# A change to a kernel

A Trainium2 kernel in raw Bass. Each change is traced through the code before it is run; then its result is given, and at the end why.

## The kernel

This version passes the check below. Parts that the changes do not touch are left out, as marked.

~~~python
from contextlib import ExitStack
import numpy as np
import concourse.bass as bass
from concourse import mybir
F32 = mybir.dt.float32
F32R = mybir.dt.float32r
ALU = mybir.AluOpType
ACT = mybir.ActivationFunctionType
AX_X = mybir.AxisListType.X
C = 64
PATCH = 16
SIDE = 14
TOK = SIDE * SIDE
CH = TOK // 2
G = 4
# ... lines 16 to 21 stand in the diff
HCH = 2 * EXPERTS
LH, LR, LD = 8, 4, 32
KEEP = TOK // 2 - 1
EPS = 1e-5
POOL_NORMS = "m3"
LN = {"a": 3, "m": 4, "3": 3, "4": 3, "5": 3, "6": 3}
POW = {n: 3 if n in POOL_NORMS else 2 for n in LN}
DEPTH1 = 3
DEPTH = 5
def at_least(eng, sem, value):
    if isinstance(value, int) and value <= 0:
        return
    eng.wait_ge(sem, value)
def wait_apart(eng, waits, sem, value):
    at_least(eng, sem, value)
    if not isinstance(value, int):
        eng.sem_inc(waits, 1)
class Links:
    def __init__(self, eng, sem, j, n):
        self.eng, self.sem, self.base, self.n, self.k = eng, sem, j * n, n, 0
    def mark(self, ins):
        self.k += 1
        ins.then_inc(self.sem, 1)
    def wait(self):
        self.eng.wait_ge(self.sem, self.base + self.k)
    def link(self, ins):
        self.mark(ins)
# ... lines 49 to 51 left out
def run_lagged(eng, pairs, depth, body):
    for i in range(depth + 2):
        body(i, lambda lag, i=i: i - lag >= 0)
    with eng.Fori(depth + 2, pairs) as i:
        body(i, lambda lag: True)
    for i in range(pairs, pairs + depth):
        body(i, lambda lag, i=i: i - lag < pairs)
def vit_tower(nc, a, out):
    B = a["x"].shape[0]
    NP = B // 2
    with ExitStack() as ctx:
        def sb(name, shape, dt=F32):
            return ctx.enter_context(nc.sbuf_tensor(name, shape, dt))
        def sem(name):
            return ctx.enter_context(nc.semaphore(name))
        bank = [ctx.enter_context(nc.psum_tensor(f"bank{i}", [128, 512], F32)) for i in range(8)]
        v_dram = nc.dram_tensor("v_scratch", (NP, 2, C, TOK), F32, kind="Internal").ap()
        ctx_dram = nc.dram_tensor("ctx_scratch", (NP, 2, TOK, HEADS * C), F32, kind="Internal").ap()
        ident = sb("ident", [128, 128])
        ident2 = sb("ident2", [128, C])
        pick = sb("pick", [C, EP, 2, C])
        pick_r = sb("pick_r", [C, EP, 2 * C], F32R)
        tie_tok = sb("tie_tok", [CH, 2, TOK])
# ... lines 75 to 81 stand in the diff
        wo_t = sb("wo_t", [128, 4, C])
        wg_hi, wg_lo = sb("wg_hi", [128, EXPERTS], F32R), sb("wg_lo", [128, EXPERTS], F32R)
        w1_hi = sb("w1_hi", [128, HCH, 128], F32R)
        w1_lo = sb("w1_lo", [128, HCH, 128], F32R)
        w2_t = sb("w2_t", [128, EP, 2, 128])
        wqk_hi, wqk_lo = sb("wqk_hi", [128, 64], F32R), sb("wqk_lo", [128, 64], F32R)
        wxa = sb("wxa", [128, 2, C + 1])
        wx_dup = sb("wx_dup", [128, 2, 2 * C])
        bdq, bdk = sb("bdq", [128, 2, 32]), sb("bdk", [128, 2, 32])
        bdv = sb("bdv", [128, 128])
        vt = sb("vt", [128, 2, C + 1])
        u_w = sb("u_w", [C + 1, LH, C])
        q_bias = sb("q_bias", [CH, 32])
# ... lines 95 to 101 stand in the diff
        tok_b = sb("tok_b", [128, 1])
        g1_dup, g2_dup = sb("g1_dup", [128, 1]), sb("g2_dup", [128, 1])
        g1_aug = sb("g1_aug", [C + 1, 1])
        ln1b, ln2b = sb("ln1b", [C, 1]), sb("ln2b", [C, 1])
        bx_c = sb("bx_c", [128, 2])
        mb1_c, fb1_c = sb("mb1_c", [128, 2]), sb("fb1_c", [128, 2])
        b1_c = sb("b1_c", [128, HCH])
        b2_c = sb("b2_c", [128, EP])
        bg_b = sb("bg_b", [CH, EXPERTS])
        bo_b, mb2_b, fb2_b = sb("bo_b", [CH, C]), sb("mb2_b", [CH, C]), sb("fb2_b", [CH, C])
        br_b = sb("br_b", [CH, 1])
        wk_dup = sb("wk_dup", [C, 128])
        wv_n, wg_n = sb("wv_n", [C, 2 * C]), sb("wg_n", [EXPERTS, 2 * C])
        wx_n = sb("wx_n", [C, 256])
        wo1_n = sb("wo1_n", [128, 2, C])
        q1_n, k1_n, v1_n = sb("q1_n", [128, LR]), sb("k1_n", [128, LR]), sb("v1_n", [128, LD])
# ... lines 118 to 124 stand in the diff
        mv = {n: sb(f"mv_{n}", [CH, G, 2]) for n in NORMS}
        ve = {n: sb(f"ve_{n}", [CH, G]) for n in NORMS}
        rstd = {n: sb(f"rstd_{n}", [CH, G]) for n in NORMS}
        y_a = sb("y_a", [CH, G, 2, C])
        x_a = sb("x_a", [128, PAIR], F32R)
        v_lin = sb("v_lin", [C, 2, TOK])
        v_tok = sb("v_tok", [CH, 2, 2, C])
        g_hi = [sb(f"g_hi{m}", [128, HEADS, TOK], F32R) for m in range(2)]
        g_lo = [sb(f"g_lo{m}", [128, HEADS, TOK], F32R) for m in range(2)]
        nmax = [sb(f"nmax{c}", [CH, HEADS]) for c in range(2)]
        psum_ = [sb(f"psums{c}", [CH, HEADS]) for c in range(2)]
        rsum = [sb(f"rsum{c}", [CH, HEADS]) for c in range(2)]
        prob = [sb(f"prob{c}", [128, HEADS * TOK]) for c in range(2)]
        prob_t = [sb(f"prob_t{c}", [128, 2 * HEADS * CH]) for c in range(2)]
# ... lines 139 to 144 stand in the diff
        wq_n = prob[1][0:C, 0:2 * HEADS * C].rearrange("p (n c) -> p n c", n=HEADS)
        wo_n = prob_t[0][0:C, 0:512]
        gs = sb("gs", [CH, G, EXPERTS])
        above = sb("above", [CH, G, EXPERTS, EXPERTS])
        tied = sb("tied", [CH, G, EXPERTS, EXPERTS])
        rank_e = sb("rank_e", [CH, G, EXPERTS])
        gmax = sb("gmax", [CH, G])
        gexp = sb("gexp", [CH, G, EXPERTS])
        gsum = sb("gsum", [CH, G])
        comb = sb("comb", [CH, G, EXPERTS])
        comb2 = sb("comb2", [CH, G, C])
        comb_t = sb("comb_t", [C, PAIR], F32R)
        comb_b = prob[0][:, :].rearrange("p (q t) -> p q t", q=EP)
        prod = prob[1][:, :].rearrange("p (q t) -> p q t", q=EP)
        x_parts = g_lo[1][:, :, :].rearrange("p n t -> p (n t)")
        x_m, x_l1, x_l2, x_l3 = (x_parts[:, k * PAIR:(k + 1) * PAIR] for k in range(4))
        turned = prob_t[0][0:CH, 0:3 * G * 2 * C].rearrange("p (k g d c) -> p k g d c", k=3, g=G, d=2)
        y_m, y_2, x4 = (turned[:, k] for k in range(3))
        tie_w = prob_t[1][0:CH, 0:G * TOK].rearrange("p (g t) -> p g t", g=G)
        w_b = prob_t[1][0:CH, G * TOK:G * TOK + PAIR]
# ... lines 165 to 173 stand in the diff
        k_t = sb("k_t", [CH, G, 32])
        ql = sb("ql", [CH, G * LH, LR])
        qmax = sb("qmax", [CH, G * LH])
        q_t = sb("q_t", [C, 2, CH])
# ... lines 178 to 184 stand in the diff
        S = {}
        def sems(names):
            for n in names.split():
                S[n] = sem(n)
# ... lines 189 to 198 stand in the diff
             "l1_qts l1_g l1_gs l1_m l1_ms l1_mt l1_mts l1_attn l1_fx l1_x3b l1_zero")
        sems("l2_xt l2_hi l2_split l2_ff l2_gelu l2_out l2_h4 l2_base")
# ... lines 201 to 206 stand in the diff
                 "wx", "bfull", "wqk", "qb", "kb", "vt", "u0", "u1", "u2", "u3", "b1m"]
        idx = {n: k for k, n in enumerate(SETUP)}
        def sbank(name):
            return bank[idx[name] % 8]
        def g_cols(g):
            c, m = g // 2, g % 2
            return slice(m * TOK + c * CH, m * TOK + (c + 1) * CH)
        N_FIRST = 13
        def weight_loads():
            col = lambda v: v.rearrange("(p a) -> p a", a=1)
            L = []
            L.append((wtok_n, a["L0_tok_W"]))
            for k in range(2):
                w = slice(k * C, (k + 1) * C)
                L.append((wq_n[:, :, w], a["L0_attn_Wq"].rearrange("(n o) c -> o n c", n=HEADS)))
                L.append((wv_n[:, w], a["L0_attn_Wv"]))
                L.append((wg_n[:, w], a["L0_ffn_Wg"]))
                L.append((w1_n[:, :, w], a["L0_ffn_W1"].rearrange("e (k p) c -> p (e k) c", k=2)))
                L.append((wk_dup[:, k * C:(k + 1) * C], a["L0_attn_Wk"]))
            L.append((wo_n, a["L0_attn_Wo"]))
# ... lines 227 to 242 left out
            L.append((ln2b[:, :], col(a["L1_attn_ln2_b"])))
            for i in range(4):
                r = slice(LD * i, LD * (i + 1))
                L.append((q1_n[r, :], a["L1_attn_Wq"]))
                L.append((k1_n[r, :], a["L1_attn_Wk"]))
                L.append((v1_n[r, :], a["L1_attn_Wv"]))
            L.append((wo1_n[:, :, :], a["L1_attn_Wo"].rearrange("(k p) o -> p k o", k=2)))
            L.append((bo_b[:, :], a["L1_attn_bo"].partition_broadcast(CH)))
            L.append((mb1_c[:, :], a["L1_attn_b1"].rearrange("(k p) -> p k", k=2)))
            L.append((m2_w[:, :, :], a["L1_attn_W2"].rearrange("(k p) o -> p k o", k=2)))
            L.append((mb2_b[:, :], a["L1_attn_b2"].partition_broadcast(CH)))
            L.append((fb1_c[:, :], a["L1_ffn_b1"].rearrange("(k p) -> p k", k=2)))
            L.append((f2_w[:, :, :], a["L1_ffn_w2"].rearrange("(k p) o -> p k o", k=2)))
            L.append((fb2_b[:, :], a["L1_ffn_b2"].partition_broadcast(CH)))
            L.append((br_b[:, :], a["L1_ffn_br"].partition_broadcast(CH)))
            return L
        N_LOADS = len(weight_loads())
        block = ctx.enter_context(nc.Block())
        @block.sync
        def _(sp):
            with nc.allow_non_contiguous_dma(reason="bias vectors, a few kB in all"):
# ... lines 264 to 277 stand in the diff
                sp.dma_start(ctx_dram[j, m, c * CH:(c + 1) * CH, :], ctx_sb[c][:, :]).then_inc(ctx_wr[c], 16)
            def read_ctx(j, m):
                for c in range(2):
                    wait_apart(sp, S["sp_waits"], ctx_wr[c], 16 * (2 * j + m + 1))
                wait_apart(sp, S["sp_waits"], S["wo_ready"], j)
                src = ctx_dram[j, m].rearrange("s n -> (s n)").rearrange("(k p t) -> p k t", k=4, t=TOK)
                sp.dma_start(ctx_r[m][:, :, :], src).then_inc(ctx_ld[m], 16)
            def write_v(j):
                wait_apart(sp, S["sp_waits"], S["v_stored"], j + 1)
                sp.dma_start(v_dram[j].rearrange("m o s -> o m s"), v_lin[:, :, :]).then_inc(S["v_written"], 16)
            def read_v(j, m):
                wait_apart(sp, S["sp_waits"], S["v_written"], 16 * (j + 1))
                wait_apart(sp, S["sp_waits"], S["pv_ready"], 4 * j - 2 + 2 * m)
                src = v_dram[j, m].rearrange("o s -> (o s)").rearrange("(k p d) -> p k d", k=2, d=C)
                sp.dma_start(v_tok[:, m, :, :], src).then_inc(v_ld[m], 16)
            def body1(i, live):
                def at(lag, step, *args):
                    if live(lag):
                        step(i - lag, *args)
                at(3, write_ctx, 1)
                at(2, write_v)
                at(3, read_ctx, 0)
                at(2, read_v, 0)
                at(3, write_ctx, 2)
                at(3, write_ctx, 3)
                at(2, read_v, 1)
                at(3, read_ctx, 1)
                at(0, load_x)
                at(2, write_ctx, 0)
            run_lagged(sp, NP, DEPTH1, body1)
            with sp.Fori(0, NP) as j:
                sp.wait_ge(S["l3_fin"], j + 1)
                for c in range(2):
                    dst = out.rearrange("(j m) (c p) d -> j c p m d", m=2, c=2)[j, c]
                    sp.dma_start(dst, o_sb[:, 2 * c:2 * c + 2, :]).then_inc(S["l3_stored"], 16)
            sp.wait_ge(S["l3_stored"], 32 * NP)
        @block.gpsimd
        def _(pool):
            k = 0
            for t, v in ((ident, 0.0), (ident2, 0.0), (tie_tok, 1.0), (tie_exp, 1.0), (half, -0.5), (eps, EPS), (pick, 0.0)):
                nc.gpsimd.memset(t[:], v).then_inc(S["consts_ready"], 1)
                k += 1
            pool.wait_ge(S["consts_ready"], k)
            nc.gpsimd.affine_select(out=ident[:], in_=ident[:], compare_op=ALU.not_equal, fill=1.0, base=0,
                                    pattern=[[-1, 128]], channel_multiplier=1).then_inc(S["consts_ready"], 1)
            nc.gpsimd.affine_select(out=tie_tok[:], in_=tie_tok[:], compare_op=ALU.is_gt, fill=0.0, base=0,
                                    pattern=[[CH, 2], [-1, TOK]], channel_multiplier=1).then_inc(S["consts_ready"], 1)
            nc.gpsimd.affine_select(out=tie_exp[:], in_=tie_exp[:], compare_op=ALU.is_gt, fill=0.0, base=0,
                                    pattern=[[1, 8], [-1, 8]], channel_multiplier=0).then_inc(S["consts_ready"], 1)
            for k, base in ((10, 0), (12, -C)):
                pool.wait_ge(S["consts_ready"], k)
                nc.gpsimd.affine_select(out=pick[:], in_=pick[:], compare_op=ALU.not_equal, fill=1.0,
                                        base=base // 2, pattern=[[-2, EP], [-1, 2], [0, C]],
                                        channel_multiplier=1).then_inc(S["consts_ready"], 1)
                nc.gpsimd.affine_select(out=ident2[:], in_=ident2[:], compare_op=ALU.not_equal, fill=1.0, base=base,
                                        pattern=[[-1, C]], channel_multiplier=1).then_inc(S["consts_ready"], 1)
            def rstd_pow(j, n):
                pool.wait_ge(S[f"ln_{n}"], LN[n] * j + 2)
                at_least(pool, S[f"pow_{n}"], POW[n] * j)
                nc.gpsimd.tensor_tensor(ve[n][:, :], mv[n][:, :, 1], eps[:, :], ALU.add).then_inc(S[f"pow_{n}"], 1)
                pool.wait_ge(S[f"pow_{n}"], POW[n] * j + 1)
                nc.gpsimd.tensor_tensor(rstd[n][:, :], ve[n][:, :], half[:, :], ALU.pow).then_inc(S[f"pow_{n}"], 1)
            def norm_apply(j, n):
                tt = nc.gpsimd.tensor_tensor
                scale = rstd[n][:, :].unsqueeze(2).to_broadcast([CH, G, C])
                pool.wait_ge(S[f"pow_{n}"], POW[n] * j + 2)
                if n == "3":
                    at_least(pool, S["l1_x3b"], j)
                    at_least(pool, S["ln_4"], LN["4"] * j)
                    dst = x3
                else:
                    at_least(pool, S["ln_m"], LN["m"] * j)
                    dst = centred
                tt(dst[:, :, :], h[:, j], mv[n][:, :, 0:1].to_broadcast([CH, G, C]),
                   ALU.subtract).then_inc(S[f"pow_{n}"], 1)
                pool.wait_ge(S[f"pow_{n}"], POW[n] * j + 3)
                if n == "3":
                    tt(x3[:, :, :], x3[:, :, :], scale, ALU.mult).then_inc(S["ln_3"], 1)
                else:
                    at_least(pool, S["xm_t"], j)
                    for k in range(2):
                        tt(y_m[:, :, k, :], centred[:, :, :], scale, ALU.mult).then_inc(S["ln_m"], 1)
            def finish_pair(j):
                pool.wait_ge(S["l3_mul"], j + 1)
# ... lines 362 to 369 stand in the diff
                nc.gpsimd.tensor_tensor(tied[:, :, :, :], tied[:, :, :, :],
                                        tie_exp[:, :, :].unsqueeze(1).to_broadcast([CH, G, EXPERTS, EXPERTS]),
                                        ALU.mult).then_inc(S["gate_rank"], 1)
                pool.wait_ge(S["gate_rank"], 2 * j + 1)
                nc.gpsimd.tensor_tensor(above[:, :, :, :], above[:, :, :, :], tied[:, :, :, :],
                                        ALU.add).then_inc(S["gate_rank"], 1)
            def sum_experts(j, ep):
                pool.wait_ge(S["prod_done"], EP * j + ep + 1)
                if ep > 1:
                    pool.wait_ge(S["prod_sum"], 3 * j + ep - 1)
                nc.gpsimd.tensor_tensor(prod[:, 0, :], prod[:, 0, :], prod[:, ep, :],
                                        ALU.add).then_inc(S["prod_sum"], 1)
            def base_mlp(j):
                pool.wait_ge(S["l1_fx"], j + 1)
                at_least(pool, S["l2_h4"], j)
                nc.gpsimd.tensor_tensor(base2[:, :, :], h[:, j], fx[:, :, :], ALU.add).then_inc(S["l2_base"], 1)
                pool.wait_ge(S["l2_base"], 2 * j + 1)
                nc.gpsimd.tensor_tensor(base2[:, :, :], base2[:, :, :],
                                        mb2_b[:, :].unsqueeze(1).to_broadcast([CH, G, C]),
                                        ALU.add).then_inc(S["l2_base"], 1)
# ... lines 390 to 393 left out
            def base_attn(j):
                pool.wait_ge(S["ln_3"], LN["3"] * (j + 1))
                at_least(pool, S["l1_fx"], j)
                nc.gpsimd.tensor_tensor(x3b[:, :, :], x3[:, :, :],
# ... lines 398 to 405 left out
            def body(i, live):
# ... lines 407 to 410 left out
                at(2, rstd_pow, "3")
                at(2, norm_apply, "3")
                at(4, rstd_pow, "6")
                at(2, rstd_pow, "4")
                at(3, rstd_pow, "5")
                at(0, rstd_pow, "m")
# ... lines 417 to 425 left out
            run_lagged(pool, NP, DEPTH, body)
        @block.tensor
        def _(pe):
            pe.wait_ge(S["w_first"], 16 * N_FIRST)
            pe.wait_ge(S["consts_ready"], 14)
            def begin(name, *needs):
                at_least(pe, S["setup_done"], idx[name] - 7)
                for n in needs:
                    pe.wait_ge(S["setup_done"], idx[n] + 1)
            def done(ins):
                ins.then_inc(S["setup_mm"], 1)
            def mm(o, l, r, start=True, stop=True):
                return nc.tensor.matmul(o, l, r, start=start, stop=stop)
            def flat(t):
                return t[:, :, :, :].rearrange("p g k c -> p g (k c)")
            w_view = wtok_n.rearrange("e (k q) -> e q k", q=PATCH)
# ... lines 442 to 447 left out
            for b in range(2):
                begin(f"a{b}")
                for k in range(4):
                    last = mm(sbank(f"a{b}")[:, k * 128:(k + 1) * 128], wq_n[:, 4 * b + k, :], wk_dup[:, :])
# ... lines 452 to 481 left out
            for k in range(2):
                last = mm(sbank("bfull")[:, k:k + 1], wx_n[:, k * 128:(k + 1) * 128], ln1b[:, :])
            done(last)
            begin("wqk", "wx", "bfull")
            for t, bd in enumerate((bdq, bdk)):
                for k in range(2):
                    last = mm(sbank("wqk")[:, t * 32:(t + 1) * 32], wx_dup[:, k, :], bd[:, k, :],
# ... lines 489 to 491 left out
            for k in range(2):
                last = mm(sbank("qb")[0:CH, 0:32], wxa[:, k, C:C + 1].to_broadcast([128, CH]), bdq[:, k, :],
                          start=(k == 0), stop=(k == 1))
            done(last)
            begin("kb")
            for k in range(2):
                last = mm(sbank("kb")[0:32, 0:1], bdk[:, k, :], wxa[:, k, C:C + 1], start=(k == 0), stop=(k == 1))
            done(last)
            begin("vt")
            for k in range(2):
                last = mm(sbank("vt")[:, k * (C + 1):(k + 1) * (C + 1)], bdv[:, :], wxa[:, k, :])
            done(last)
            for i in range(4):
                begin(f"u{i}", "vt")
                r = slice(LD * i, LD * (i + 1))
                for k in range(2):
                    last = mm(sbank(f"u{i}")[0:C + 1, k * C:(k + 1) * C], vt[r, k, :], wo1_n[r, k, :])
                done(last)
            begin("b1m")
            for k in range(2):
                last = mm(sbank("b1m")[:, k:k + 1], m1_n[0:C, k * 128:(k + 1) * 128], ln2b[:, :])
            done(last)
            pe.wait_ge(S["setup_done"], len(SETUP) + 1)
            def mm2(o, hi, lo, x):
                mm(o, hi, x, start=True, stop=False)
# ... lines 517 to 527 stand in the diff
                pe.wait_ge(S["tok_stored"], j + 1)
                for c in range(2):
                    last = nc.tensor.transpose(bank[0][0:CH, 256 + c * 128:256 + (c + 1) * 128],
                                               h_t[:, c * CH:(c + 1) * CH], ident[:, :])
                last.then_inc(S["h0_ready"], 1)
            def turn_norm(y, o, ln, j, ready):
                pe.wait_ge(S[ln], LN[ln[3:]] * (j + 1))
                for g in range(G):
                    last = nc.tensor.transpose(o[:, g_cols(g)], y[:, g, 0:2 * C], ident[0:CH, 0:CH])
                last.then_inc(S[ready], 1)
            def v_mm(j):
                pe.wait_ge(S["xt_split"], j + 1)
                mm2(bank[0][0:C, 0:PAIR], wv_hi[:, :], wv_lo[:, :], x_a[:, :]).then_inc(S["v_ready"], 1)
            def g_mm(j, s):
                m, k = s // 4, s % 4
                if s == 0:
                    pe.wait_ge(S["xt_split"], j + 1)
                at_least(pe, S["g_split"], 8 * j + s - 1)
                for n in (2 * k, 2 * k + 1):
                    w = slice(n * 128, (n + 1) * 128)
                    last = mm2(bank[2 + s % 2][:, (n % 2) * TOK:(n % 2 + 1) * TOK], a_hi[:, w], a_lo[:, w],
                               x_a[:, m * TOK:(m + 1) * TOK])
                last.then_inc(S["g_ready"], 1)
            def scores(j, u, k):
# ... lines 552 to 556 left out
                for n in (2 * k, 2 * k + 1):
                    r = slice(c * CH, (c + 1) * CH)
                    last = mm2(bank[4 + s % 2][0:CH, (n % 2) * TOK:(n % 2 + 1) * TOK], g_hi[m][:, n, r],
                               g_lo[m][:, n, r], x_a[:, m * TOK:(m + 1) * TOK])
# ... lines 561 to 573 left out
            def weigh_v(j, u, k):
# ... lines 575 to 582 left out
                for n in (2 * k, 2 * k + 1):
                    for tc in range(2):
                        last = mm(bank[7][0:CH, n * C:(n + 1) * C], pt[:, tc, n, :], v_tok[:, m, tc, :],
# ... lines 586 to 588 left out
            def out_proj(j, g):
                c, m = g // 2, g % 2
                if g == 0:
                    for mm_ in range(2):
                        pe.wait_ge(ctx_ld[mm_], 16 * (j + 1))
                    pe.wait_ge(S["exp_done"], min(16 * j + 31, 16 * NP) if isinstance(j, int) else 16 * j + 31)
                for k in range(4):
                    last = mm(bank[4][0:CH, g * C:(g + 1) * C], ctx_r[m][:, k, c * CH:(c + 1) * CH], wo_t[:, k, :],
# ... lines 597 to 599 left out
            def turn_a(j):
                turn_norm(flat(y_a), bank[0], "ln_a", j, "xt_ready")
# ... lines 602 to 676 left out
            run_lagged(pe, NP, DEPTH1, body1)
            def gate_mm(j):
                pe.wait_ge(S["xm_split"], j + 1)
                for g in range(G):
                    o = bank[4][0:CH, PAIR + g * EXPERTS:PAIR + (g + 1) * EXPERTS]
                    mm(o, x_m[:, g_cols(g)], wg_hi[:, :], start=True, stop=False)
                    last = mm(o, x_m[:, g_cols(g)], wg_lo[:, :], start=False, stop=True)
                last.then_inc(S["gate_ready"], 1)
            def turn_gate(j):
                wait_apart(pe, S["pe_waits"], S["gate_link"], GATE_LINKS * (j + 1))
# ... lines 687 to 689 left out
            def spread_gate(j, ep):
# ... lines 691 to 694 left out
                mm(bank[4][:, 0:PAIR], pick_r[:, ep, :], comb_t[:, :]).then_inc(S["cb_ready"], 1)
# ... lines 696 to 701 left out
            def ff2(j, ep):
# ... lines 703 to 706 left out
                for hc in range(2):
                    for r in range(2):
                        last = mm(bank[2 + ep % 2][r * C:(r + 1) * C, 0:PAIR], w2_t[:, ep, hc, r * C:(r + 1) * C],
                                  hid[:, ep % 2, 2 * r + hc, :], start=(hc == 0), stop=(hc == 1))
                last.then_inc(S["ff2_ready"], 1)
            def moe_out(j):
                pe.wait_ge(S["prod_sum"], 3 * j + 3)
                for g in range(G):
                    last = mm(bank[2][0:CH, g * C:(g + 1) * C], prod[:, 0, g_cols(g)], ident2[:, :])
# ... lines 716 to 719 left out
            def l1_q(j):
                pe.wait_ge(S["l1_kb"], j + 1)
                for g in range(G):
                    o = bank[5][0:CH, g * 32:(g + 1) * 32]
                    mm(o, x_l1[:, g_cols(g)], wqk_hi[:, 0:32], start=True, stop=False)
                    last = mm(o, x_l1[:, g_cols(g)], wqk_lo[:, 0:32], start=False, stop=True)
                last.then_inc(S["l1_q"], 1)
            def l1_kt(j):
                wait_apart(pe, S["pe_waits"], S["l1_klink"], KLINKS * (j + 1))
# ... lines 729 to 733 left out
            def l1_g(j):
                pe.wait_ge(S["l1_kts"], j + 1)
                for m in range(2):
                    for c in range(2):
                        last = mm(bank[5][0:C + 1, 256 + m * 32:256 + (m + 1) * 32], n3[:, 2 * c + m, C:2 * C + 1],
                                  k_t[:, 2 * c + m, :], start=(c == 0), stop=(c == 1))
                last.then_inc(S["l1_g"], 1)
            def l1_qt(j):
                pe.wait_ge(S["l1_gs"], j + 1)
                wait_apart(pe, S["pe_waits"], S["l1_qlink"], QLINKS * (j + 1))
# ... lines 744 to 746 left out
            def l1_m(j):
                for n in range(LH):
                    last = mm(bank[5][0:C, 320 + n * 8:320 + (n + 1) * 8], u_w[:, n, :],
                              kx[:, :, n * LR:(n + 1) * LR])
                last.then_inc(S["l1_m"], 1)
            def l1_mt(j):
                wait_apart(pe, S["pe_waits"], S["l1_ms"], j + 1)
                nc.tensor.transpose(bank[5][0:C, 384:384 + C], m_t[:, :, :, :].rearrange("p m n r -> p (m n r)"),
                                    ident[0:C, 0:C]).then_inc(S["l1_mt"], 1)
            def l1_attn(j):
                pe.wait_ge(S["l1_mts"], 2 * (j + 1))
                pe.wait_ge(S["l1_qts"], j + 1)
                for c in range(2):
                    last = mm(bank[5][0:CH, c * 128:(c + 1) * 128], q_t[:, c, :],
# ... lines 761 to 769 left out
            def mlp_out(j, b, gelu, hid_t, w, ready):
                pe.wait_ge(S[gelu], 2 * j + 2)
                for g in range(G):
                    for k in range(2):
                        last = mm(bank[b][0:CH, g * C:(g + 1) * C], hid_t[:, k, g_cols(g)], w[:, k, :],
# ... lines 775 to 779 left out
            def l3_wi(j):
                wait_apart(pe, S["pe_waits"], S["l3_wb"], j + 1)
# ... lines 782 to 849 left out
            pe.wait_ge(S["wo_added"], NP)
            run_lagged(pe, NP, DEPTH, body2)
        @block.scalar
        def _(act):
            with nc.allow_non_contiguous_dma(reason="bias vectors, a few kB in all"):
                for k, (dst, src) in enumerate(weight_loads()):
                    if k % 2 == 1:
                        act.dma_start(dst, src).then_inc(S["w_first" if k < N_FIRST else "w_loaded"], 16)
            act.wait_ge(S["w_loaded"], 16 * (N_LOADS - N_FIRST))
            def hi_part(j, dst, b, ready, hi, free, free_at):
                act.wait_ge(S[ready], j + 1)
                at_least(act, S[free], free_at)
                nc.scalar.activation(dst[:, :], bank[b][:, 0:PAIR], ACT.Copy).then_inc(S[hi], 1)
            def exps(j, u, k):
# ... lines 864 to 868 left out
                for n in (2 * k, 2 * k + 1):
                    last = nc.scalar.activation(prob[c][0:CH, n * TOK:(n + 1) * TOK],
                                                bank[4 + s % 2][0:CH, (n % 2) * TOK:(n % 2 + 1) * TOK], ACT.Exp,
# ... lines 872 to 886 left out
            def store_tok(j):
                act.wait_ge(S["tok_ready"], j + 1)
                at_least(act, S["h0_ready"], j)
                nc.scalar.activation(h_t[:, :], bank[0][:, 0:TOK], ACT.Identity,
                                     bias=tok_b[:, :]).then_inc(S["tok_stored"], 1)
            def hi_a(j):
                hi_part(j, x_a, 0, "xt_ready", "xt_hi", "scores_ready", 16 * j)
# ... lines 894 to 931 left out
            run_lagged(act, NP, DEPTH1, body1)
            def relu(j, q):
# ... lines 934 to 937 left out
                nc.scalar.activation(hid[:, ep % 2, q % 4, :], bank[q % 2][:, 0:PAIR], ACT.Relu,
# ... lines 939 to 1007 left out
                at(0, relu, 0)
                at(0, relu, 1)
                at(0, gate_exp)
                at(0, relu, 2)
                at(0, relu, 3)
                at(0, relu, 4)
                at(0, relu, 5)
                at(0, store_comb)
                at(0, relu, 6)
                at(0, relu, 7)
                at(0, store_gate, 0)
                at(4, l3_gelu, 0)
                at(0, relu, 8)
                at(0, store_gate, 1)
                at(0, relu, 9)
                at(0, store_gate, 2)
                at(1, hi_l1)
                at(0, relu, 10)
            run_lagged(act, NP, DEPTH, body2)
        @block.vector
        def _(dve):
# ... lines 1029 to 1035 stand in the diff
            zero.mark(V.memset(comb2[:], 0.0))
            zero.mark(V.memset(n3[:, :, 2 * C:2 * C + 1], 1.0))
            zero.mark(V.memset(g1_aug[C:C + 1, :], 1.0))
            zero.wait()
            dve.wait_ge(S["consts_ready"], 14)
            zero.mark(V.tensor_copy(pick_r[:, :, :], pick[:, :, :, :].rearrange("p q r d -> p q (r d)")))
            dve.wait_ge(S["w_first"], 16 * N_FIRST)
            def start(name):
                dve.wait_ge(S["setup_mm"], idx[name] + 1)
            def finish(ins):
                ins.then_inc(S["setup_done"], 1)
            def split(hi, lo, src, scalar):
                zero.link(V.tensor_scalar(hi, src, scalar, None, ALU.mult))
                return V.scalar_tensor_tensor(out=lo, in0=src, scalar=scalar, in1=hi.bitcast(F32), op0=ALU.mult,
                                              op1=ALU.subtract)
# ... lines 1051 to 1058 stand in the diff
                w = slice(512 * b, 512 * (b + 1))
                finish(split(a_hi[:, w], a_lo[:, w], sbank(f"a{b}")[:, :], scale))
            start("wv")
            finish(split(wv_hi[:, :], wv_lo[:, :], sbank("wv")[:, 0:C], 1.0))
            start("wo")
            finish(V.tensor_copy(wo_t[:, :, :], sbank("wo")[:, 0:4 * C].rearrange("p (k o) -> p k o", k=4)))
            start("wg")
            finish(split(wg_hi[:, :], wg_lo[:, :], sbank("wg")[:, 0:EXPERTS], 1.0))
            for b in range(4):
                start(f"w1_{b}")
                w = slice(4 * b, 4 * b + 4)
                finish(split(w1_hi[:, w, :].rearrange("p q n -> p (q n)"), w1_lo[:, w, :].rearrange("p q n -> p (q n)"),
                             sbank(f"w1_{b}")[:, :], 1.0))
            for b in range(2):
                start(f"w2_{b}")
                finish(V.tensor_copy(w2_t[:, 2 * b:2 * b + 2, :, :].rearrange("p q k n -> p (q k n)"),
                                     sbank(f"w2_{b}")[:, :]))
            dve.wait_ge(S["w_loaded"], 16 * (N_LOADS - N_FIRST))
            for i in range(4):
                r = slice(LD * i, LD * (i + 1))
                for k in range(2):
                    n = 4 * k + i
                    zero.mark(V.tensor_copy(bdq[r, k, n * LR:(n + 1) * LR], q1_n[r, :]))
                    zero.mark(V.tensor_copy(bdk[r, k, n * LR:(n + 1) * LR], k1_n[r, :]))
                zero.mark(V.tensor_copy(bdv[r, r], v1_n[r, :]))
            zero.wait()
            start("wx")
            wx_t = sbank("wx")[:, 0:2 * C].rearrange("p (k c) -> p k c", k=2)
            zero.mark(V.tensor_copy(wx_dup[:, :, 0:C], wx_t))
            zero.mark(V.tensor_copy(wx_dup[:, :, C:2 * C], wx_t))
            finish(V.tensor_copy(wxa[:, :, 0:C], wx_t))
            start("bfull")
            finish(tt(wxa[:, :, C], sbank("bfull")[:, 0:2], bx_c[:, :], ALU.add))
            start("wqk")
            finish(split(wqk_hi[:, :], wqk_lo[:, :], sbank("wqk")[:, 0:64], g1_dup[:, 0:1]))
            start("qb")
            finish(V.tensor_copy(q_bias[:, :], sbank("qb")[0:CH, 0:32]))
            start("kb")
            finish(V.tensor_copy(k_bias[:, :], sbank("kb")[0:32, 0:1]))
            start("vt")
            finish(V.tensor_copy(vt[:, :, :], sbank("vt")[:, 0:2 * (C + 1)].rearrange("p (k c) -> p k c", k=2)))
            for i in range(4):
                start(f"u{i}")
                finish(V.tensor_scalar(u_w[:, i::4, :],
# ... lines 1103 to 1105 left out
            zero.mark(tt(m1_bias[:, :], sbank("b1m")[:, 0:2], mb1_c[:, :], ALU.add))
            split_m = split(m1_hi[:, :], m1_lo[:, :], m1_n[:, :], g2_dup[:, 0:1])
            zero.mark(split_m)
            zero.mark(split(f1_hi[:, :], f1_lo[:, :], f1_n[:, :], 1.0))
            zero.link(V.tensor_copy(wr_hi[:, :], wr_n[:, 0:1].to_broadcast([128, CH])))
            finish(tt(wr_lo[:, :], wr_n[:, 0:1].to_broadcast([128, CH]), wr_hi[:, :].bitcast(F32), ALU.subtract))
            zero.wait()
            V.engine_nop().then_inc(S["setup_done"], 1)
            def ln_stats(n, j, src, ready, ready_at):
                wait_apart(dve, S["dve_waits"], S[ready], ready_at)
                if n in POOL_NORMS:
                    wait_apart(dve, S["dve_waits"], S[f"ln_{n}"], LN[n] * j)
                L = Links(dve, S[f"ln_{n}"], j, LN[n])
                for g in range(G):
                    last = V.bn_stats(st[n][:, g, :], src(g))
                L.mark(last)
                wait_apart(dve, S["dve_waits"], L.sem, L.base + L.k)
                for g in range(G):
                    last = V.bn_aggr(mv[n][:, g, :], st[n][:, g, :])
                L.mark(last)
            def ln_apply(n, j, src, dst, free=None, free_at=0):
# ... lines 1127 to 1129 left out
                for g in range(G):
                    o, x = dst(g), src(g)
# ... lines 1132 to 1135 left out
            def lo_part(j, dst, b, hi, split_sem):
                dve.wait_ge(S[hi], j + 1)
                tt(dst[C:128, :], bank[b][C:128, 0:PAIR], dst[C:128, :].bitcast(F32),
# ... lines 1139 to 1167 left out
            def store_v(j):
                dve.wait_ge(S["v_ready"], j + 1)
                at_least(dve, S["v_written"], 16 * j)
                V.tensor_copy(v_lin[:, :, :], bank[0][0:C, 0:PAIR].rearrange("p (m t) -> p m t", m=2))\
                    .then_inc(S["v_stored"], 1)
# ... lines 1173 to 1177 left out
            def add_attention(j):
                dve.wait_ge(S["wo_ready"], j + 1)
                dve.wait_ge(S["h0_stored"], j + 1)
                tt(h[:, j], bank[4][0:CH, 0:256].rearrange("p (g c) -> p g c", g=G), h[:, j],
                   ALU.add).then_inc(S["wo_added"], 1)
            def store_h0(j):
                dve.wait_ge(S["h0_ready"], j + 1)
                V.tensor_copy(h[:, j], bank[0][0:CH, 256:512].rearrange("p (g c) -> p g c", g=G))\
                    .then_inc(S["h0_stored"], 1)
            def attn_stats(j):
                ln_stats("a", j, lambda g: h[:, j, g, :], "h0_stored", j + 1)
            def attn_apply(j):
                ln_apply("a", j, lambda g: h[:, j, g, :], lambda g: y_a[:, g, :, :], "xt_ready", j)
            def lo_a(j):
                lo_part(j, x_a, 0, "xt_hi", "xt_split")
# ... lines 1193 to 1242 left out
            run_lagged(dve, NP, DEPTH1, body1)
# ... lines 1244 to 1250 left out
            def gate_scores(j):
# ... lines 1252 to 1256 left out
                L.mark(tt(gexp[:, :, :], gs[:, :, :], gmax[:, :].unsqueeze(2).to_broadcast([CH, G, EXPERTS]), ALU.add))
                other = gs[:, :, :].unsqueeze(2).to_broadcast([CH, G, EXPERTS, EXPERTS])
                own = gs[:, :, :].unsqueeze(3).to_broadcast([CH, G, EXPERTS, EXPERTS])
                L.mark(tt(above[:, :, :, :], other, own, ALU.is_gt))
                L.mark(tt(tied[:, :, :, :], other, own, ALU.is_equal))
            def gate_weights(j):
# ... lines 1263 to 1275 left out
                L.mark(tt(comb2[:, :, 32:32 + EXPERTS], comb[:, :, :], comb2[:, :, 0:EXPERTS], ALU.subtract))
# ... lines 1277 to 1284 left out
            def k_norm(j):
# ... lines 1286 to 1288 left out
                tt(kl[:, :, :], kl[:, :, :], krec[:, :].unsqueeze(2).to_broadcast([32, 2, TOK]),
# ... lines 1290 to 1299 left out
            def q_norm(j):
# ... lines 1301 to 1305 left out
                L.mark(tt(ql[:, :, :], ql[:, :, :], qmax[:, :].unsqueeze(2).to_broadcast([CH, G * LH, LR]), ALU.mult))
                L.end()
            def store(j, dst, src, ready, done, free=None):
# ... lines 1309 to 1311 left out
                V.tensor_copy(dst, src).then_inc(S[done], 1)
# ... lines 1313 to 1318 left out
            def rank_ties(j):
                dve.wait_ge(S["l3_wis"], j + 1)
                for g in range(G):
                    c, m = g // 2, g % 2
                    V.scalar_tensor_tensor(out=tie_w[:, g, :], in0=w_b[:, m * TOK:(m + 1) * TOK], scalar=w_i[:, g:g + 1],
                                           in1=tie_tok[:, c, :], op0=ALU.is_equal, op1=ALU.mult)\
                        .then_inc(S["l3_rank"], 1)
            def rank_tokens(j):
                for g in range(G):
                    c, m = g // 2, g % 2
                    dve.wait_ge(S["l3_rank"], 9 * j + g + 1)
                    V.scalar_tensor_tensor(out=tie_w[:, g, :], in0=w_b[:, m * TOK:(m + 1) * TOK], scalar=w_i[:, g:g + 1],
# ... lines 1331 to 1344 left out
            def store_qm(j):
                store(j, q_t[:, :, :], bank[5][0:C, 0:TOK].rearrange("p (c t) -> p c t", c=2), "l1_m", "l1_qts",
# ... lines 1347 to 1351 left out
            def add_fx(j):
# ... lines 1353 to 1356 left out
                tt(fx[:, :, :], tokens(5), x3b[:, :, :], ALU.add).then_inc(S["l1_fx"], 1)
            def add_h4(j):
# ... lines 1359 to 1361 left out
                tt(h4[:, :, :], tokens(6), base2[:, :, :], ALU.add).then_inc(S["l2_h4"], 1)
# ... lines 1363 to 1367 left out
            def norm_stats(j, n):
# ... lines 1369 to 1372 left out
                elif n == "4":
                    ln_stats(n, j, lambda g: x3[:, g, :], "ln_3", LN["3"] * (j + 1))
# ... lines 1375 to 1378 left out
            def norm_apply(j, n):
                if n == "4":
                    ln_apply(n, j, lambda g: x3[:, g, :],
# ... lines 1382 to 1431 left out
            run_lagged(dve, NP, DEPTH, body2)
# ... lines 1433 to 1438 left out
def kernel(**inputs):
# ... lines 1440 to 1451 left out
    shape = (inputs["x"].shape[0], TOK, C)
# ... lines 1453 to 1456 left out
~~~

## The check

Each version is built for the chip and then run in the instruction-level simulator with its race detector on. The run must end, and the outputs must be finite and agree with the reference within bounds. A version can fail by a data race, a semaphore race, a deadlock, NaN or inf, wrong values, a read of memory that it has not written, or a refusal by the build. The simulator fills memory that was never written with NaN and refuses most reads of bytes that still belong to an earlier tile.

## Change 1, to the kernel above

~~~diff
--- before.py
+++ after.py
@@ -16,6 +16,8 @@
 PAIR = 2 * TOK
 IMG_ROW = 64
 XROWS = IMG_ROW + 48
+HALF_PX = PATCH // 2
+XW = SIDE * SIDE * PATCH
 HEADS = 8
 EXPERTS = 8
 EP = EXPERTS // 2
@@ -75,7 +77,7 @@
         tie_exp = sb("tie_exp", [CH, EXPERTS, EXPERTS])
         eps = sb("eps", [CH, G])
         half = sb("half", [CH, G])
-        w_tok = sb("w_tok", [XROWS, PATCH, 2 * C])
+        w_tok = sb("w_tok", [XROWS, HALF_PX, C])
         a_hi = sb("a_hi", [128, HEADS * 128], F32R)
         a_lo = sb("a_lo", [128, HEADS * 128], F32R)
         wv_hi, wv_lo = sb("wv_hi", [128, C], F32R), sb("wv_lo", [128, C], F32R)
@@ -95,7 +97,6 @@
         k_bias = sb("k_bias", [32, 1])
         m1_hi, m1_lo = sb("m1_hi", [128, 256], F32R), sb("m1_lo", [128, 256], F32R)
         f1_hi, f1_lo = sb("f1_hi", [128, 256], F32R), sb("f1_lo", [128, 256], F32R)
-        m1_s = sb("m1_s", [128, 256])
         m1_bias = sb("m1_bias", [128, 2])
         wr_hi, wr_lo = sb("wr_hi", [128, CH], F32R), sb("wr_lo", [128, CH], F32R)
         m2_w, f2_w = sb("m2_w", [128, 2, C]), sb("f2_w", [128, 2, C])
@@ -118,7 +119,7 @@
         m1_n, f1_n = sb("m1_n", [128, 256]), sb("f1_n", [128, 256])
         wr_n = sb("wr_n", [128, 1])
         h = sb("h", [CH, NP, G, C])
-        x_sb = sb("x_sb", [XROWS, SIDE, SIDE * PATCH])
+        x_raw = sb("x_raw", [XROWS, 2, HALF_PX + XW])
         h_t = sb("h_t", [128, TOK])
         NORMS = "am3456"
         st = {n: sb(f"st_{n}", [CH, G, 6]) for n in NORMS}
@@ -139,6 +140,7 @@
         ctx_sb = [sb(f"ctx_sb{c}", [CH, HEADS * C]) for c in range(2)]
         ctx_r = [sb(f"ctx_r{m}", [128, 4, TOK]) for m in range(2)]
         hid = sb("hid", [128, 2, 4, PAIR])
+        x_px = hid[0:XROWS, :, :, :].rearrange("p a b t -> p (a b t)").rearrange("p (m q t) -> p m q t", m=2, q=HALF_PX)
         w1_n = hid[:, :, :, :].rearrange("p a b t -> p (a b t)")[:, 0:HCH * 2 * C].rearrange("p (q c) -> p q c", q=HCH)
         w2_n = prob_t[1][:, 0:EP * 256].rearrange("p (q n) -> p q n", q=EP)
         wtok_n = prob[0][0:C, 0:3 * PATCH * PATCH]
@@ -165,9 +167,8 @@
         base3 = prob_t[1][0:CH, G * TOK + PAIR:G * TOK + PAIR + G * C].rearrange("p (g c) -> p g c", g=G)
         fx, h4, o_t, o_sb = (ctx_sb[k // 2][:, :].rearrange("p (k g c) -> p k g c", k=2, g=G)[:, k % 2] for k in range(4))
         hid2, hid3 = (ctx_r[m][:, :, :].rearrange("p (k m) t -> p k (m t)", k=2) for m in range(2))
-        x3 = sb("x3", [CH, G, C])
-        x3b = sb("x3b", [CH, G, C])
-        centred = sb("centred", [CH, G, C])
+        late = x_raw[0:CH, 0, 0:4 * G * C].rearrange("p (k g c) -> p k g c", k=4, g=G)
+        x3, x3b, centred, base2 = (late[:, k] for k in range(4))
         n3 = sb("n3", [CH, G, 2 * C + 1])
         kl = sb("kl", [32, 2, TOK])
         kmax, ksum, krec = sb("kmax", [32, 2]), sb("ksum", [32, 2]), sb("krec", [32, 2])
@@ -178,7 +179,6 @@
         kx = sb("kx", [C + 1, 2, 32])
         m_t = sb("m_t", [C, 2, LH, LR])
         m_bd = sb("m_bd", [C, 2, C])
-        base2 = sb("base2", [CH, G, C])
         w_i = sb("w_i", [CH, G])
         rank_w = sb("rank_w", [CH, G])
         w_sel = sb("w_sel", [CH, G])
@@ -189,10 +189,10 @@
         sems("w_first w_loaded consts_ready zeroed setup_mm setup_done setup_link")
         for n in NORMS:
             sems(f"ln_{n} pow_{n}")
-        sems("x_loaded tok_ready tok_stored h0_ready h0_stored xt_ready xt_hi xt_split v_ready v_stored "
+        sems("x_ld0 x_ld1 x_spread tok_ready tok_stored h0_ready h0_stored xt_ready xt_hi xt_split v_ready v_stored "
              "v_written v_ld0 v_ld1 g_ready g_hi_ready g_split scores_ready max_ready exp_done pt_ready pt_dve pt_act "
              "pv_ready ctx_norm ctx_wr0 ctx_wr1 ctx_ld0 ctx_ld1 wo_ready wo_added recip_done")
-        sems("sp_waits pe_waits dve_waits")
+        sems("sp_waits pe_waits dve_waits pool_waits")
         sems("xm_t xm_hi xm_split gate_ready gate_link gate_rank gate_exp comb_ready comb_stored cb_ready cb_stored ff1_ready "
              "relu_done ff2_ready prod_done prod_sum moe_ready moe_added")
         sems("l1_xt l1_hi l1_split l1_k l1_kb l1_klink l1_kexp l1_kt l1_kts l1_q l1_qlink l1_qexp "
@@ -201,6 +201,7 @@
         sems("l3_xt l3_hi l3_split l3_w l3_wb l3_wi l3_wis l3_rank l3_ff l3_gelu l3_out l3_t l3_mul l3_fin l3_base "
              "l3_stored")
         v_ld = (S["v_ld0"], S["v_ld1"])
+        x_ld = (S["x_ld0"], S["x_ld1"])
         ctx_wr, ctx_ld = (S["ctx_wr0"], S["ctx_wr1"]), (S["ctx_ld0"], S["ctx_ld1"])
         GATE_LINKS, KLINKS, QLINKS = 12, 3, 6
         SETUP = ["tok0", "tok1", "a0", "a1", "wv", "wo", "wg", "w1_0", "w1_1", "w1_2", "w1_3", "w2_0", "w2_1",
@@ -264,14 +265,17 @@
                 for k, (dst, src) in enumerate(weight_loads()):
                     if k % 2 == 0:
                         sp.dma_start(dst, src).then_inc(S["w_first" if k < N_FIRST else "w_loaded"], 16)
-            sp.wait_ge(S["zeroed"], 1)
+            sp.wait_ge(S["zeroed"], 2)
             def load_x(j):
-                wait_apart(sp, S["sp_waits"], S["tok_ready"], j)
                 for m in range(2):
-                    for ch in range(3):
-                        p = IMG_ROW * m + PATCH * ch
-                        src = a["x"].rearrange("(j m) c (r q) w -> j m c q r w", m=2, q=PATCH)[j, m, ch]
-                        sp.dma_start(x_sb[p:p + PATCH, :, :], src).then_inc(S["x_loaded"], 16)
+                    wait_apart(sp, S["sp_waits"], S["x_spread"], 2 * j + m - 1)
+                    for half in range(2):
+                        at_px = HALF_PX * (1 - half)
+                        for ch in range(3):
+                            p = IMG_ROW * half + PATCH * ch
+                            src = a["x"].rearrange("(j m) c (r q) w -> j m c q r w", m=2, q=PATCH)[j, m, ch]
+                            dst = x_raw[p:p + PATCH, m, at_px:at_px + XW].rearrange("p (r w) -> p r w", r=SIDE)
+                            sp.dma_start(dst, src).then_inc(x_ld[m], 16)
             def write_ctx(j, u):
                 m, c = u // 2, u % 2
                 wait_apart(sp, S["sp_waits"], S["ctx_norm"], 4 * j + u + 1)
@@ -362,8 +366,19 @@
                 pool.wait_ge(S["l3_base"], j + 1)
                 at_least(pool, S["l3_stored"], 32 * j)
                 nc.gpsimd.tensor_tensor(o_sb[:, :, :], o_t[:, :, :], base3[:, :, :], ALU.add).then_inc(S["l3_fin"], 1)
+            def spread_x(j):
+                for m in range(2):
+                    wait_apart(pool, S["pool_waits"], x_ld[m], 96 * (j + 1))
+                    wait_apart(pool, S["pool_waits"], S["tok_ready"], j)
+                    src = x_raw[:, m, HALF_PX:HALF_PX + XW].rearrange("p (r c q) -> p r c q", r=SIDE, q=PATCH)
+                    dst = x_px[:, m, :, :].rearrange("p q (r c) -> p r c q", r=SIDE)
+                    nc.gpsimd.tensor_copy(dst, src[:, :, :, 0:HALF_PX]).then_inc(S["x_spread"], 1)
             pool.wait_ge(S["consts_ready"], 14)
-            with pool.Fori(0, NP) as j:
+            pool.wait_ge(S["setup_done"], idx["w1_3"] + 1)
+            spread_x(0)
+            rstd_pow(0, "a")
+            with pool.Fori(1, NP) as j:
+                spread_x(j)
                 rstd_pow(j, "a")
             def gate_ranks(j):
                 pool.wait_ge(S["gate_link"], GATE_LINKS * j + 5)
@@ -517,11 +532,12 @@
                 return mm(o, lo, x, start=False, stop=True)
             def tok_part(j, q0, q1):
                 if q0 == 0:
-                    pe.wait_ge(S["x_loaded"], 96 * (j + 1))
+                    pe.wait_ge(S["x_spread"], 2 * (j + 1))
                     at_least(pe, S["v_stored"], j)
-                for q in range(q0, q1):
-                    last = mm(bank[0][:, 0:TOK], w_tok[:, q, :], x_sb[:, :, q::PATCH],
-                              start=(q == 0), stop=(q == PATCH - 1))
+                for q in range(q0 // 2, q1 // 2):
+                    for m in range(2):
+                        last = mm(bank[0][m * C:(m + 1) * C, 0:TOK], w_tok[:, q, :], x_px[:, m, q, :],
+                                  start=(q == 0), stop=(q == HALF_PX - 1))
                 if q1 == PATCH:
                     last.then_inc(S["tok_ready"], 1)
             def h0_turn(j):
@@ -1029,7 +1045,8 @@
             V = nc.vector
             def tt(o, x, y, op):
                 return V.tensor_tensor(o, x, y, op)
-            V.memset(x_sb[32:IMG_ROW, :, :], 0.0).then_inc(S["zeroed"], 1)
+            for m in range(2):
+                V.memset(x_raw[32:IMG_ROW, m, :], 0.0).then_inc(S["zeroed"], 1)
             zero = Links(dve, S["setup_link"], 0, 0)
             for t in (w_tok[:], bdq[:], bdk[:], bdv[:], m_bd[:]):
                 zero.mark(V.memset(t, 0.0))
@@ -1051,8 +1068,7 @@
             for b in range(2):
                 start(f"tok{b}")
                 o = sbank(f"tok{b}")[0:48, :].rearrange("p (q e) -> p q e", e=C)
-                zero.mark(V.tensor_copy(w_tok[0:48, 8 * b:8 * b + 8, 0:C], o))
-                finish(V.tensor_copy(w_tok[IMG_ROW:IMG_ROW + 48, 8 * b:8 * b + 8, C:2 * C], o))
+                finish(V.tensor_copy(w_tok[IMG_ROW * b:IMG_ROW * b + 48, :, :], o))
             scale = float(np.float32(1.0) / np.sqrt(HEADS).astype(np.float32))
             for b in range(2):
                 start(f"a{b}")
~~~

### Trace

1. Hunks in order.
   - Constants HALF_PX = 8 and XW = 3136.
   - w_tok shrinks to [112, 8, 64].
   - m1_s is gone.
   - x_sb becomes x_raw [112, 2, 3144].
   - x_px is a view of hid.
   - x3, x3b, centred and base2 become `late`, a view of x_raw.
   - Semaphores: x_loaded goes; x_ld0, x_ld1, x_spread and pool_waits come.
   - SP: the zeroed wait is 2, and load_x writes two halves per image.
   - Pool: spread_x is added, with a setup_done wait and a peeled trip 0.
   - PE: tok_part makes two 64-column matmuls per q.
   - DVE: two memsets of x_raw and one tok copy per b.

2. Geometry of the load. `dst = x_raw[p:p + PATCH, m, at_px:at_px + XW]` is 16 partitions by 3136 = 14 x 224, matching source [q, r, w]. Half 0 sits at columns 8..3143 on rows 0..47, half 1 at 0..3135 on rows 64..111. The copy reads `x_raw[:, m, 8:3144]` as (r c q), q below 8. On rows 0..47 it gets pixels 0..7 of each patch. On rows 64..111 slice position s is source pixel s + 8, so pixels 8..15. The last patch reads absolute columns 3128..3135. Are the unwritten columns touched (0..7 on rows 0..31, 3136..3143 on rows 64..111)? The q limit and slice start leave both out.

3. Rows 48..63. `V.memset(x_raw[32:IMG_ROW, m, :], 0.0)` runs for both m. SP waits zeroed >= 2 before any DMA into `x_raw`, and the Pool waits for the DMAs, so both the overwrite of rows 32..47 and the Pool read are ordered. Those rows of w_tok are zeroed by the memset kept in the list. 0 times 0 adds nothing.

4. Weights. Setup bank tok b holds pixel columns 8b..8b+7, as the old destination `8 * b:8 * b + 8` shows. The new copy puts them at rows 64b..64b+47, q 0..7, the same pairing as the x halves. 8 x 64 = 512 matches the source view. The w_tok memset precedes this copy by `zero.wait()`. One zero.mark per b vanished; Links.wait uses its own count k, so no constant is stale. finish still gives one setup_done per name.

5. Matmul. Output `bank[0][m * C:(m + 1) * C, 0:TOK]`, stationary [112, 64], moving [112, 196] contiguous. Two accumulation groups interleave in bank 0; does the m = 1 start erase m = 0? The Trainium skill's PSUM page says first_mm clears the bank only on the quadrants written; m = 0 owns quadrants 0 and 1, m = 1 owns 2 and 3. Each gets start at q = 0 and stop at q = 7. The output start partitions 0 and 64 are legal column positions. The sum over 112 rows and 8 steps covers 48 x 16 products. The tok_part call splits are left out, but q0 // 2 and q1 // 2 tile 0..8 for any contiguous splits from 0 to 16.

6. Load counts. Each m receives 2 x 3 DMAs of 16 = 96. The Pool waits `96 * (j + 1)` per m. Pair 0: thresholds -1 and 0, skipped. Pair 1: m = 0 waits x_spread 1, m = 1 waits 2. Pair 5: 9 and 10. Last pair: 2NP-3 and 2NP-2. In each case the awaited copy is that of the previous pair, same m. No increment of x_ld[m] for pair j+1 can start before the Pool's wait for pair j has passed, so the count cannot be met by mixed DMAs.

7. x_px reuse. spread_x(j) waits tok_ready >= j, raised by the last matmul (m = 1, q = 7) of pair j-1; the TensorE page says matmuls complete in program order, so all x_px reads are over. PE waits x_spread 2(j+1), both copies. For j = 0 the wait is skipped, and the earlier owner of those bytes is w1_n. Could the Pool overwrite it too early? idx["w1_3"] = 10, so the wait is setup_done >= 11. DVE reaches that finish only after setup_mm >= 11, when the w1 matmuls are done. Phase 2's ReLU writes hid on ACT; that body's PE results follow every tok_part in PE order. The middle waits of relu are unseen.

8. Pool operand legality. The copy is F32 SBUF to SBUF, [112, 14, 14, 8] on both sides, three free dims (source steps 224, 16, 1; destination 14, 1, 196). Existing Pool operands `tied` also use three free dims. No PSUM is touched.

9. Deadlock. Pool order is spread(0), rstd(0), spread(1), rstd(1), and so on. spread(j) is now behind rstd_pow(j-1, "a"), which needs attn_stats(j-1). Does PE need spread(j) before producing that? tok_part(j) already waits v_stored >= j, meaning v of pair j-1, which comes from the normalised rows of j-1 and therefore from that rstd. The new edge repeats an old one. SP's load_x(j) needs spread(j-1), which needs tok_part(j-2) and load_x(j-1), both earlier; the old wait on tok_ready j was stronger. The Pool's setup wait depends on DVE and PE, which need only consts_ready 14, given before it.

10. The late alias. x_raw[0:98, 0, 0:1024] splits as 4 x 4 x 64. The printed writers (norm_apply, base_attn, base_mlp) are Pool instructions in the phase 2 body, after its last spread_x, which itself waited for the last DMAs into m = 0. norm_apply "m" further waits for pow_m, fed by ln_m from DVE after phase 1. Could centred be touched in phase 1? ln_apply's middle lines are left out; the printed attention call passes y_a and h only. The four views are disjoint, and x3 is written by the Pool before DVE reads it through ln_3.

11. Space per partition: w_tok -6144, m1_s -1024, four buffers -4096, x +12608; net +1344 bytes. The printed buffers other than h sum to about 175.4 kB. h is 1024 x NP, with NP not printed; at NP = 32 the sum is near 208.2 kB against about 212,992. The exact total cannot be formed, but growth is small. Three extra semaphores leave the total under the 256 on the core, of which some are reserved.

12. Leftover names: x_sb, x_loaded and m1_s appear in no printed remaining line. pool.sem_inc follows the other engines' usage.

13. Weighing. No certain fault was found. The riskiest new access is the Pool's first write of x_px over w1_n, closed by `pool.wait_ge(S["setup_done"], idx["w1_3"] + 1)`; next is the late alias, closed by the Pool's pow_m wait in norm_apply and the x_ld waits. Residual risk lies in SBUF space and in the unseen ln_apply lines. The forecast is a pass.

Verdict before the run: it passes the check (chance of passing: 85 in 100).

### Result

The version passed the check. It also gave the right result on a Trainium2 chip.

## Why change 1 passed

A near version failed with a data race:

~~~text
RaceCondition: Serialization hazard (Pool instruction with Q7 core 0 writing SBUF partitions 32-47 then Pool instruction with Q7 core 2 writing SBUF partitions 32-47): the earlier instruction is Pool instruction #5 and engine Pool is only synchronized with Pool instructions through #4 when the current instruction issues; two Q7 cores both reading, or both writing, the same 16 SBUF partitions at the same time can corrupt data and hang the Pool engine (seen on trn2 hardware). Make the Pool engine wait for the earlier instruction's completion before it issues the current one.
Earlier instruction:
[cut]
~~~

From that version to this one:

~~~diff
--- before.py
+++ after.py
@@ -193,5 +193,5 @@
              "v_written v_ld0 v_ld1 g_ready g_hi_ready g_split scores_ready max_ready exp_done pt_ready pt_dve pt_act "
              "pv_ready ctx_norm ctx_wr0 ctx_wr1 ctx_ld0 ctx_ld1 wo_ready wo_added recip_done")
-        sems("sp_waits pe_waits dve_waits")
+        sems("sp_waits pe_waits dve_waits pool_waits")
         sems("xm_t xm_hi xm_split gate_ready gate_link gate_rank gate_exp comb_ready comb_stored cb_ready cb_stored ff1_ready "
              "relu_done ff2_ready prod_done prod_sum moe_ready moe_added")
@@ -318,5 +318,4 @@
         @block.gpsimd
         def _(pool):
-            nc.gpsimd.memset(x_raw[32:IMG_ROW, 1, :], 0.0).then_inc(S["zeroed"], 1)
             k = 0
             for t, v in ((ident, 0.0), (ident2, 0.0), (tie_tok, 1.0), (tie_exp, 1.0), (half, -0.5), (eps, EPS), (pick, 0.0)):
@@ -370,6 +369,6 @@
             def spread_x(j):
                 for m in range(2):
-                    pool.wait_ge(x_ld[m], 96 * (j + 1))
-                    at_least(pool, S["tok_ready"], j)
+                    wait_apart(pool, S["pool_waits"], x_ld[m], 96 * (j + 1))
+                    wait_apart(pool, S["pool_waits"], S["tok_ready"], j)
                     src = x_raw[:, m, HALF_PX:HALF_PX + XW].rearrange("p (r c q) -> p r c q", r=SIDE, q=PATCH)
                     dst = x_px[:, m, :, :].rearrange("p q (r c) -> p r c q", r=SIDE)
@@ -1047,5 +1046,6 @@
             def tt(o, x, y, op):
                 return V.tensor_tensor(o, x, y, op)
-            V.memset(x_raw[32:IMG_ROW, 0, :], 0.0).then_inc(S["zeroed"], 1)
+            for m in range(2):
+                V.memset(x_raw[32:IMG_ROW, m, :], 0.0).then_inc(S["zeroed"], 1)
             zero = Links(dve, S["setup_link"], 0, 0)
             for t in (w_tok[:], bdq[:], bdk[:], bdv[:], m_bd[:]):
~~~

It most easily breaks at the zeroing of rows 32 to 63 of `x_raw`. This version keeps both memsets on the Vector engine: `V.memset(x_raw[32:IMG_ROW, m, :], 0.0)` for m = 0 and 1. SP loads `x_raw` only after `sp.wait_ge(S["zeroed"], 2)`.

The near version gave the m = 1 half to the Pool as its first printed instruction. That operand starts at partition 32. In a Pool compute instruction the Q7 cores are counted from the operand's start partition, so core 0 writes partitions 32-47. The memset of `ident`, [128, 128] from partition 0, follows with no wait, and there core 2 writes 32-47. The message reports that core pair, with instruction #5 unfinished. It does not name the second instruction, so `ident` is likely.

The deciding rule comes from the message: two Q7 cores must not both write the same 16 partitions at once, and the Pool must wait for the earlier completion. The GPSIMD page supports it: consecutive Pool instructions are no barrier between cores.

In this version every printed Pool compute operand starts at partition 0, including the new `x_raw[:, m, ...]` and `x_px`, so each core keeps its own partitions. The other new risks, `x_px` over `w1_n` and `late` over `x_raw`, are held by the `setup_done` wait for the first, and by the x_ld waits and the Pool's pow_m wait in norm_apply for the second.

The trace in hindsight. The forecast was right, but no step examined the hazard the near version shows. Step 3 ordered the memset against the loads without considering its engine, and step 8 checked the Pool operands' dimensions but not their start partitions. Steps 5 to 7 carried the rest: quadrants, counts, and `setup_done` >= 11.

Step 9 is false in "which need only consts_ready 14": both PE and DVE also wait for `w_first` at 16 * 13 = 208. SP and ACT issue those loads before their later waits, so no cycle arises.

The net of 1344 bytes recounts correctly. Steps 5, 7, 10 and 11 leaned on left-out lines or an unprinted NP. The pass settles the space doubt for the built size and shows no race from the unseen `ln_apply` or relu lines.

To carry over. When a change adds a Pool compute instruction or moves one onto the Pool, compare its start partition with its Pool neighbours'. If the starts differ and the same 16 partitions fall to different Q7 cores, look for a completion wait between them.
